# A change to a kernel

A Trainium2 kernel in Tile for eight cores. Each change is traced through the code before it is run; then its result is given, and at the end why.

## The inputs

From the reference program:

~~~python
kernel_name = 'mk_rec_standalone_d1_rec_r8_06926e'
_drawn_inputs = setup_float32
def setup_float32(seed: int=0):
    np.random.seed(seed)
    _w = jnp.asarray
    def _rec_inputs():
        import jax
        import jax.numpy as jnp
        _rk = jax.random.key(0)
        r_inputs = -0.000292821 + 1.00034 * jax.random.normal(jax.random.fold_in(_rk, 1), (1024, 32, 64), jnp.float32)
        return r_inputs
    r_inputs = _rec_inputs()
    def _L0_rec_setup():
        import jax, jax.numpy as jnp
        import numpy as np
        B, F_SIZE, DIM = (256, 32, 64)
        LAYER_SIZES = (128, 128)
        def _cin_forward(inputs, Ws, bs):
            batch, _, dim = inputs.shape
            x0 = inputs
            h = inputs
            finals = []
            n_layers = len(Ws)
            for i in range(n_layers):
                H = h.shape[1]
                M = x0.shape[1]
                z = jnp.einsum('bhd,bmd->bhmd', h, x0).reshape(batch, H * M, dim)
                out = jnp.einsum('bcd,oc->bod', z, Ws[i]) + bs[i][None, :, None]
                out = jax.nn.relu(out)
                size = Ws[i].shape[0]
                if i != n_layers - 1:
                    h = out[:, :size // 2, :]
                    finals.append(out[:, size // 2:, :])
                else:
                    finals.append(out)
            result = jnp.concatenate(finals, axis=1)
            return jnp.sum(result, axis=-1)
        key = jax.random.key(0)
        k1, k2, k3 = jax.random.split(key, 3)
        inputs = jax.random.normal(k1, (B, F_SIZE, DIM), dtype=jnp.float32)
        W0 = jax.random.normal(k2, (128, F_SIZE * F_SIZE), dtype=jnp.float32) * 0.03
        b0 = jnp.zeros((128,), dtype=jnp.float32)
        W1 = jax.random.normal(k3, (128, 64 * F_SIZE), dtype=jnp.float32) * 0.03
        b1 = jnp.zeros((128,), dtype=jnp.float32)
        return {'inputs': inputs, 'W0': W0, 'b0': b0, 'W1': W1, 'b1': b1}
    _L0_rec_all = _L0_rec_setup()
    _L0_rec_in = {k: v for k, v in _L0_rec_all.items() if k in ('W0', 'b0', 'W1', 'b1')}
    del _L0_rec_all
    return {'r_inputs': r_inputs, 'L0_rec_W0': _L0_rec_in['W0'], 'L0_rec_b0': _L0_rec_in['b0'], 'L0_rec_W1': _L0_rec_in['W1'], 'L0_rec_b1': _L0_rec_in['b1']}
def setup_float32(seed=0):
    import zlib
    import numpy as np
    out = dict(_drawn_inputs(seed))
    spreads = {'L0_rec_b0': (0.0, 0.1), 'L0_rec_b1': (0.0, 0.1)}
    factors = {}
    for name, (base, spread) in spreads.items():
        noise = np.random.default_rng([zlib.crc32(name.encode()), seed]).standard_normal(out[name].shape)
        drawn = base * np.exp(spread * noise) if base else spread * noise
        out[name] = jnp.asarray(drawn.astype(out[name].dtype))
    for name, factor in factors.items():
        out[name] = (out[name] * factor).astype(out[name].dtype)
    return out
def setup_inputs():
    return {k: jnp.asarray(v).astype(jnp.bfloat16) for k, v in setup_float32(0).items()}
~~~

## The kernel

This version passes the check below.

~~~python
from concourse import mybir
import concourse.bass as bass
BF = mybir.dt.bfloat16
F32 = mybir.dt.float32
AF = mybir.ActivationFunctionType
ALU = mybir.AluOpType
SG = 2048
NSG = 4
GROUPS = [(0, 512), (512, 512), (1024, 1024)] + [(1024 * k, 1024) for k in range(2, 7)] + [(7168, 512), (7680, 512)]
EARLY = 6144 // 64
def input_shard_spec():
    return {"r_inputs": (("core_a", "core_b", "hbm"), None, None)}
def kernel(tc, ins, outs):
    nc = tc.nc
    x, W0, b0, W1, b1 = (ins[k] for k in ("r_inputs", "L0_rec_W0", "L0_rec_b0", "L0_rec_W1", "L0_rec_b1"))
    out = outs[0]
    PS = bass.MemoryType.PSUM
    xd = nc.dram_tensor("xd", [48, 128, 64], BF)
    with (
        tc.tile_pool(name="const", bufs=1) as const,
        tc.tile_pool(name="xp", bufs=2) as xp,
        tc.tile_pool(name="ap", bufs=3) as apool,
        tc.tile_pool(name="zp", bufs=4) as zp,
        tc.tile_pool(name="ps", bufs=1, space=PS) as ps,
    ):
        def view(base, off, dims):
            return bass.AP(base.tensor, base.offset + off, [list(base.ap[0])] + [list(d) for d in dims])
        wh = const.tile([128, 48, 32], BF, name="wh")
        w1s = const.tile([128, 64, 32], BF, name="w1s")
        def stage(eng, lo, hi):
            return (lambda: eng.dma_start(out=xd[0:32, lo:hi, :], in_=x[lo:hi, :, :].rearrange("b m d -> m b d")),
                    lambda: eng.dma_start(out=xd[32:48, lo:hi, :], in_=x[lo:hi, 0:16, :].rearrange("b m d -> m b d")))
        stage(nc.sync, 0, 8)[0]()
        stage(nc.scalar, 0, 8)[1]()
        nc.sync.dma_start(out=wh[:, 0:32, :], in_=W0[:, :].rearrange("o (h m) -> o h m", m=32))
        for f in stage(nc.scalar, 8, 32):
            f()
        for f in stage(nc.gpsimd, 32, 64) + stage(nc.gpsimd, 64, 128):
            f()
        ones = const.tile([128, 128], BF, name="ones")
        ident = const.tile([128, 128], BF, name="ident")
        nc.vector.memset(ones[:], 1.0)
        nc.gpsimd.affine_select(out=ident[:], in_=ones[:], pattern=[[-1, 128]], base=0, channel_multiplier=1,
                                compare_op=ALU.is_equal, fill=0.0)
        flat = xd[:, :, :].rearrange("m b d -> m (b d)")
        def src(row, dims, n, col):
            return bass.AP(flat.tensor, flat.offset + row * 8192 + col, [[8192 * s, c] for s, c in dims] + [[1, n]])
        xt = {}
        def alloc_x(k):
            xt[k] = dict(S=xp.tile([128, 4, SG], BF, name="S"), U=xp.tile([128, SG], BF, name="U"),
                         D=xp.tile([128, 512], BF, name="D"), E=xp.tile([128, 512], BF, name="E"))
        def load_u(eng, k, lo, hi):
            for c in range(4):
                eng.dma_start(out=xt[k]["U"][32 * c:32 * c + 32, lo:hi], in_=src(0, [(1, 4), (4, 8)], hi - lo, SG * k + lo))
        def load_s(eng, k, lo, hi):
            for t in range(4):
                eng.dma_start(out=xt[k]["S"][:, t, lo:hi], in_=src(t, [(1, 16), (4, 8)], hi - lo, SG * k + lo))
        def load_de(eng, k):
            for name, row in (("D", 0), ("E", 16)):
                a = bass.AP(flat.tensor, flat.offset + row * 8192 + SG * k, [[512, 4], [8192, 32], [1, 512]])
                eng.dma_start(out=xt[k][name][:], in_=a)
        alloc_x(0)
        load_u(nc.scalar, 0, 0, 512)
        load_s(nc.sync, 0, 0, 512)
        load_de(nc.sync, 0)
        load_u(nc.sync, 0, 512, SG)
        load_s(nc.sync, 0, 512, SG)
        bias16 = const.tile([128, 2], BF, name="bias16")
        bias = const.tile([128, 2], F32, name="bias")
        nc.scalar.dma_start(out=bias16[:, 0:1], in_=b0[:].unsqueeze(1))
        nc.scalar.dma_start(out=bias16[:, 1:2], in_=b1[:].unsqueeze(1))
        nc.scalar.dma_start(out=w1s[:], in_=W1[:, :].rearrange("o (h m) -> o h m", m=32))
        alloc_x(1)
        load_u(nc.sync, 1, 0, SG)
        load_s(nc.sync, 1, 0, SG)
        load_de(nc.sync, 1)
        wm = const.tile([128, 32, 48], BF, name="wm")
        nc.vector.tensor_copy(wm[:, :, 0:32], wh[:, 0:32, :])
        nc.vector.tensor_copy(wm[:, :, 32:48], wh[:, 0:32, 0:16])
        nc.vector.tensor_copy(wh[:, 32:48, :], wh[:, 0:16, :])
        sp = const.tile([128, 4, 4, 32], BF, name="sp")
        whf = wh[:].rearrange("o h m -> o (h m)")
        wmf = wm[:].rearrange("o h m -> o (h m)")
        for t in range(4):
            nc.vector.tensor_tensor(sp[:, t].rearrange("o c (r a) -> o c r a", a=8), view(wmf, t, [[4, 4], [49, 4], [196, 8]]),
                                    view(whf, 32 * t, [[128, 4], [33, 4], [132, 8]]), op=ALU.add)
        nc.vector.tensor_scalar_mul(sp[:, 0, 0, :], sp[:, 0, 0, :], 0.5)
        spl = const.tile([128, 4, 32], BF, name="spl")
        nc.vector.tensor_copy(spl[:], view(wmf, 16, [[0, 4], [49, 32]]))
        nc.vector.tensor_copy(bias[:], bias16[:])
        l0 = const.tile([128, 5, 128], BF, name="l0")
        l1 = const.tile([128, 16, 128], BF, name="l1")
        wps = ps.tile([128, 512], F32, name="wps", tag="o10")
        for t in range(4):
            nc.tensor.matmul(wps[:, 128 * t:128 * t + 128], sp[:, t].rearrange("o c r -> o (c r)"), ident[:], start=True, stop=True)
        nc.scalar.copy(l0[:, 0:4, :], wps[:].rearrange("p (j o) -> p j o", o=128))
        wps2 = ps.tile([128, 128], F32, name="wps2", tag="o11")
        nc.tensor.matmul(wps2[:], spl[:].rearrange("o r s -> o (r s)"), ident[:], start=True, stop=True)
        nc.scalar.copy(l0[:, 4, :], wps2[:])
        w1d = const.tile([128, 64, 48], BF, name="w1d")
        nc.gpsimd.tensor_copy(w1d[:, :, 0:32], w1s[:])
        nc.gpsimd.tensor_copy(w1d[:, :, 32:48], w1s[:, :, 0:16])
        w1f = w1d[:].rearrange("o h m -> o (h m)")
        w1p = const.tile([128, 4, 4, 16, 8], BF, name="w1p")
        for i in range(4):
            nc.gpsimd.tensor_copy(w1p[:, i], view(w1f, 48 * i, [[1, 4], [193, 16], [4, 8]]))
            wq = ps.tile([128, 512], F32, name="wq", tag="o1%d" % i)
            for t in range(4):
                nc.tensor.matmul(wq[:, 128 * t:128 * t + 128], w1p[:, i, t].rearrange("o h m -> o (h m)"), ident[:], start=True, stop=True)
            nc.scalar.copy(l1[:, 4 * i:4 * i + 4, :], wq[:].rearrange("p (j o) -> p j o", o=128))
        s0 = const.tile([128, 128], F32, name="s0")
        s1 = const.tile([128, 128], F32, name="s1")
        def bcast(t, k):
            return t.unsqueeze(1).to_broadcast([128, k, t.shape[1]])
        acc0 = {}
        Aof = {}
        def left(k):
            zl = zp.tile([128, 512], BF, name="zl", tag="zl", bufs=2)
            nc.vector.tensor_mul(zl[:], xt[k]["D"][:], xt[k]["E"][:])
            acc0[k] = [ps.tile([128, 512], F32, name="o0%d" % r, tag="o0%d" % r) for r in range(4)]
            for r in range(4):
                nc.tensor.matmul(acc0[k][r][:], l0[32 * r:32 * r + 32, 4, :], zl[32 * r:32 * r + 32, :], start=True, stop=False)
        def layer0(g):
            c0, n = GROUPS[g]
            k, off = c0 // SG, c0 % SG
            S, U = xt[k]["S"], xt[k]["U"]
            o = acc0[k][off // 512:(off + n) // 512]
            z = zp.tile([128, 4, n], BF, name="z0", tag="z")
            for t in range(0, 4, 1024 // n):
                e = t + 1024 // n
                if e - t == 1:
                    nc.vector.tensor_mul(z[:, t, :], U[:, off:off + n], S[:, t, off:off + n])
                else:
                    nc.vector.tensor_mul(z[:, t:e, :], bcast(U[:, off:off + n], e - t), S[:, t:e, off:off + n])
            for t in range(4):
                for c in range(n // 512):
                    nc.tensor.matmul(o[c][:], l0[:, t, :], z[:, t, 512 * c:512 * c + 512], start=False, stop=(t == 3))
            hr = apool.tile([128, n], BF, name="hr", tag="hr")
            if g == 0:
                nc.vector.tensor_scalar(hr[0:64, :], o[0][0:64, :], bias[0:64, 0:1], 0.0, op0=ALU.add, op1=ALU.max)
                ho = apool.tile([128, n], BF, name="junk", tag="junk")
            else:
                ho = hr
            for j in range(n // 64):
                b = c0 // 64 + j
                nc.scalar.activation(ho[:, 64 * j:64 * j + 64], o[j // 8][:, 64 * (j % 8):64 * (j % 8) + 64], AF.Relu,
                                     bias=bias[:, 0:1], accum_out=s0[:, b:b + 1])
            A = []
            for i in range(4):
                a = apool.tile([128, n], BF, name="A%d" % i, tag="A%d" % i)
                nc.sync.dma_start(out=a[:], in_=hr[i:64:4, :].unsqueeze(1).to_broadcast([16, 8, n]))
                A.append(a)
            Aof[g] = A
        turn = [0]
        def layer1(g):
            c0, n = GROUPS[g]
            k, off = c0 // SG, c0 % SG
            S = xt[k]["S"]
            A = Aof.pop(g)
            nb = n // 512
            last = g == len(GROUPS) - 1
            o = []
            for c in range(nb):
                o.append(ps.tile([128, 512], F32, name="o1", tag="o1%d" % (turn[0] % 4)))
                turn[0] += 1
            junk = apool.tile([128, n], BF, name="junk", tag="junk")
            for i in range(4):
                z = zp.tile([128, 3, n], BF, name="z1", tag="z")
                zq = zp.tile([128, n], BF, name="zq", tag="zq", bufs=4)
                nc.gpsimd.tensor_mul(zq[:], A[i][:], S[:, 3, off:off + n])
                if g == 0:
                    for t in range(3):
                        nc.vector.tensor_mul(z[:, t, :], A[i][:], S[:, t, off:off + n])
                else:
                    nc.vector.tensor_mul(z[:], bcast(A[i][:], 3), S[:, 0:3, off:off + n])
                for t in range(4):
                    for c in range(nb):
                        rhs = (z[:, t, :] if t < 3 else zq[:])[:, 512 * c:512 * c + 512]
                        nc.tensor.matmul(o[c][:], l1[:, 4 * i + t, :], rhs, start=(i == 0 and t == 0), stop=(i == 3 and t == 3))
            nbat = n // 64
            na = nbat // 2 if last else nbat
            b = c0 // 64
            for j in range(na):
                nc.scalar.activation(junk[:, 64 * j:64 * j + 64], o[j // 8][:, 64 * (j % 8):64 * (j % 8) + 64], AF.Relu,
                                     bias=bias[:, 1:2], accum_out=s1[:, b + j:b + j + 1])
            if last:
                jf = const.tile([128, 4, 64], F32, name="jf")
                nc.vector.tensor_scalar(jf[:], o[0][:, 64 * na:512].rearrange("p (b d) -> p b d", d=64), bias[:, 1:2], 0.0,
                                        op0=ALU.add, op1=ALU.max)
                nc.vector.reduce_sum(s1[:, b + na:b + nbat], jf[:], axis=mybir.AxisListType.X)
        def ship(lo, hi):
            k = hi - lo
            s0b = const.tile([128, k], BF, name="s0b%d" % lo)
            s1b = const.tile([128, k], BF, name="s1b%d" % lo)
            fp = ps.tile([128, 192], F32, name="fp", tag="o00")
            mine = const.tile([k, 192], BF, name="mine%d" % lo)
            every = const.tile([k, 8, 192], BF, name="every%d" % lo)
            nc.vector.tensor_copy(s0b[64:128, :], s0[64:128, lo:hi])
            nc.tensor.matmul(fp[0:k, 0:64], s0b[64:128, :], ident[64:128, 64:128], start=True, stop=True)
            nc.vector.tensor_copy(s1b[:], s1[:, lo:hi])
            nc.tensor.matmul(fp[0:k, 64:192], s1b[:], ident[:], start=True, stop=True)
            nc.vector.tensor_copy(mine[:], fp[0:k, :])
            with tc.collective(replica_groups=[list(range(8))], shared_outs=[every[:]], sems=1) as cc:
                (recv,) = cc.sems
                cc.remote_dma_broadcast_einops(every[:], mine[:], remote_sem=recv, repeat="R p f -> S p R f")
                cc.wait_inc(recv, 16, acquire=[every[:]])
            nc.sync.dma_start(out=out.rearrange("(r p) f -> p r f", r=8)[lo:hi], in_=every[:])
        sgs = [[g for g, (c, n) in enumerate(GROUPS) if c // SG == k] for k in range(NSG)]
        def layer0_sg(k):
            left(k)
            for g in sgs[k]:
                layer0(g)
        layer0_sg(0)
        layer1(0)
        layer0_sg(1)
        for g in sgs[0][1:]:
            layer1(g)
        for k in range(1, NSG):
            if k + 1 < NSG:
                alloc_x(k + 1)
                load_u(nc.sync, k + 1, 0, SG)
                load_s(nc.sync, k + 1, 0, SG)
                load_de(nc.sync, k + 1)
                layer0_sg(k + 1)
            for g in sgs[k]:
                layer1(g)
            if k == 2:
                ship(0, EARLY)
        ship(EARLY, 128)
~~~

## The check

Each version is built for the chip and then run in the instruction-level simulator with its race detector on. The run must end, and the outputs must be finite and agree with the reference within bounds. A version can fail by a data race, a semaphore race, a deadlock, NaN or inf, wrong values, a read of memory that it has not written, or a refusal by the build. The simulator fills memory that was never written with NaN and refuses most reads of bytes that still belong to an earlier tile. Tile gives a tile its slot at its first write; tiles of one tag take their slots in the order in which the code first writes them, while other ready work may be reordered; a deadlock over slots is found when the kernel is built.

## Change 1, to the kernel above

~~~diff
--- before.py
+++ after.py
@@ -18,120 +18,120 @@
     xd = nc.dram_tensor("xd", [48, 128, 64], BF)
     with (
         tc.tile_pool(name="const", bufs=1) as const,
-        tc.tile_pool(name="xp", bufs=2) as xp,
+        tc.tile_pool(name="xp", bufs=3) as xp,
         tc.tile_pool(name="ap", bufs=3) as apool,
         tc.tile_pool(name="zp", bufs=4) as zp,
         tc.tile_pool(name="ps", bufs=1, space=PS) as ps,
     ):
         def view(base, off, dims):
             return bass.AP(base.tensor, base.offset + off, [list(base.ap[0])] + [list(d) for d in dims])
-        wh = const.tile([128, 48, 32], BF, name="wh")
-        w1s = const.tile([128, 64, 32], BF, name="w1s")
-        def stage(eng, lo, hi):
-            return (lambda: eng.dma_start(out=xd[0:32, lo:hi, :], in_=x[lo:hi, :, :].rearrange("b m d -> m b d")),
-                    lambda: eng.dma_start(out=xd[32:48, lo:hi, :], in_=x[lo:hi, 0:16, :].rearrange("b m d -> m b d")))
-        stage(nc.sync, 0, 8)[0]()
-        stage(nc.scalar, 0, 8)[1]()
-        nc.sync.dma_start(out=wh[:, 0:32, :], in_=W0[:, :].rearrange("o (h m) -> o h m", m=32))
-        for f in stage(nc.scalar, 8, 32):
-            f()
-        for f in stage(nc.gpsimd, 32, 64) + stage(nc.gpsimd, 64, 128):
-            f()
-        ones = const.tile([128, 128], BF, name="ones")
-        ident = const.tile([128, 128], BF, name="ident")
-        nc.vector.memset(ones[:], 1.0)
-        nc.gpsimd.affine_select(out=ident[:], in_=ones[:], pattern=[[-1, 128]], base=0, channel_multiplier=1,
-                                compare_op=ALU.is_equal, fill=0.0)
         flat = xd[:, :, :].rearrange("m b d -> m (b d)")
         def src(row, dims, n, col):
             return bass.AP(flat.tensor, flat.offset + row * 8192 + col, [[8192 * s, c] for s, c in dims] + [[1, n]])
         xt = {}
+        U = const.tile([128, 8192], BF, name="U")
         def alloc_x(k):
-            xt[k] = dict(S=xp.tile([128, 4, SG], BF, name="S"), U=xp.tile([128, SG], BF, name="U"),
-                         D=xp.tile([128, 512], BF, name="D"), E=xp.tile([128, 512], BF, name="E"))
-        def load_u(eng, k, lo, hi):
+            xt[k] = dict(S=xp.tile([128, 4, SG], BF, name="S"), D=xp.tile([128, 512], BF, name="D"),
+                         E=xp.tile([128, 512], BF, name="E"))
+        def stage_main(eng, lo, hi):
+            eng.dma_start(out=xd[0:32, lo:hi, :], in_=x[lo:hi, :, :].rearrange("b m d -> m b d"))
+        def stage_dup(eng, lo, hi):
+            eng.dma_start(out=xd[32:48, lo:hi, :], in_=x[lo:hi, 0:16, :].rearrange("b m d -> m b d"))
+        def load_u(eng, lo, hi):
             for c in range(4):
-                eng.dma_start(out=xt[k]["U"][32 * c:32 * c + 32, lo:hi], in_=src(0, [(1, 4), (4, 8)], hi - lo, SG * k + lo))
-        def load_s(eng, k, lo, hi):
-            for t in range(4):
-                eng.dma_start(out=xt[k]["S"][:, t, lo:hi], in_=src(t, [(1, 16), (4, 8)], hi - lo, SG * k + lo))
-        def load_de(eng, k):
+                eng.dma_start(out=U[32 * c:32 * c + 32, lo:hi], in_=src(0, [(1, 4), (4, 8)], hi - lo, lo))
+        def load_s(eng, lo, hi):
+            k = lo // SG
+            for t in range(4):
+                eng.dma_start(out=xt[k]["S"][:, t, lo - SG * k:hi - SG * k], in_=src(t, [(1, 16), (4, 8)], hi - lo, lo))
+        def load_de(eng, k, r0, r1):
             for name, row in (("D", 0), ("E", 16)):
-                a = bass.AP(flat.tensor, flat.offset + row * 8192 + SG * k, [[512, 4], [8192, 32], [1, 512]])
-                eng.dma_start(out=xt[k][name][:], in_=a)
-        alloc_x(0)
-        load_u(nc.scalar, 0, 0, 512)
-        load_s(nc.sync, 0, 0, 512)
-        load_de(nc.sync, 0)
-        load_u(nc.sync, 0, 512, SG)
-        load_s(nc.sync, 0, 512, SG)
+                a = bass.AP(flat.tensor, flat.offset + row * 8192 + SG * k + 512 * r0, [[512, r1 - r0], [8192, 32], [1, 512]])
+                eng.dma_start(out=xt[k][name][32 * r0:32 * r1, :], in_=a)
+        wh = const.tile([128, 48, 32], BF, name="wh")
+        w1s = const.tile([128, 64, 32], BF, name="w1s")
         bias16 = const.tile([128, 2], BF, name="bias16")
         bias = const.tile([128, 2], F32, name="bias")
-        nc.scalar.dma_start(out=bias16[:, 0:1], in_=b0[:].unsqueeze(1))
-        nc.scalar.dma_start(out=bias16[:, 1:2], in_=b1[:].unsqueeze(1))
-        nc.scalar.dma_start(out=w1s[:], in_=W1[:, :].rearrange("o (h m) -> o h m", m=32))
-        alloc_x(1)
-        load_u(nc.sync, 1, 0, SG)
-        load_s(nc.sync, 1, 0, SG)
-        load_de(nc.sync, 1)
-        wm = const.tile([128, 32, 48], BF, name="wm")
-        nc.vector.tensor_copy(wm[:, :, 0:32], wh[:, 0:32, :])
-        nc.vector.tensor_copy(wm[:, :, 32:48], wh[:, 0:32, 0:16])
-        nc.vector.tensor_copy(wh[:, 32:48, :], wh[:, 0:16, :])
-        sp = const.tile([128, 4, 4, 32], BF, name="sp")
-        whf = wh[:].rearrange("o h m -> o (h m)")
-        wmf = wm[:].rearrange("o h m -> o (h m)")
-        for t in range(4):
-            nc.vector.tensor_tensor(sp[:, t].rearrange("o c (r a) -> o c r a", a=8), view(wmf, t, [[4, 4], [49, 4], [196, 8]]),
-                                    view(whf, 32 * t, [[128, 4], [33, 4], [132, 8]]), op=ALU.add)
-        nc.vector.tensor_scalar_mul(sp[:, 0, 0, :], sp[:, 0, 0, :], 0.5)
-        spl = const.tile([128, 4, 32], BF, name="spl")
-        nc.vector.tensor_copy(spl[:], view(wmf, 16, [[0, 4], [49, 32]]))
-        nc.vector.tensor_copy(bias[:], bias16[:])
+        ones = const.tile([128, 128], BF, name="ones")
+        ident = const.tile([128, 128], BF, name="ident")
+        def prologue():
+            alloc_x(0)
+            stage_main(nc.sync, 0, 8)
+            stage_dup(nc.scalar, 0, 8)
+            nc.scalar.dma_start(out=wh[:, 0:32, :], in_=W0[:, :].rearrange("o (h m) -> o h m", m=32))
+            nc.vector.memset(ones[:], 1.0)
+            nc.gpsimd.affine_select(out=ident[:], in_=ones[:], pattern=[[-1, 128]], base=0, channel_multiplier=1,
+                                    compare_op=ALU.is_equal, fill=0.0)
+            nc.gpsimd.dma_start(out=bias16[:, 0:1], in_=b0[:].unsqueeze(1))
+            stage_main(nc.gpsimd, 8, 32)
+            stage_dup(nc.gpsimd, 8, 32)
+            nc.gpsimd.dma_start(out=w1s[:], in_=W1[:, :].rearrange("o (h m) -> o h m", m=32))
+            nc.gpsimd.dma_start(out=bias16[:, 1:2], in_=b1[:].unsqueeze(1))
+            stage_main(nc.gpsimd, 32, 64)
+            stage_dup(nc.gpsimd, 32, 64)
+            load_u(nc.scalar, 0, 512)
+            load_s(nc.sync, 0, 512)
+            load_de(nc.sync, 0, 0, 1)
         l0 = const.tile([128, 5, 128], BF, name="l0")
         l1 = const.tile([128, 16, 128], BF, name="l1")
-        wps = ps.tile([128, 512], F32, name="wps", tag="o10")
-        for t in range(4):
-            nc.tensor.matmul(wps[:, 128 * t:128 * t + 128], sp[:, t].rearrange("o c r -> o (c r)"), ident[:], start=True, stop=True)
-        nc.scalar.copy(l0[:, 0:4, :], wps[:].rearrange("p (j o) -> p j o", o=128))
-        wps2 = ps.tile([128, 128], F32, name="wps2", tag="o11")
-        nc.tensor.matmul(wps2[:], spl[:].rearrange("o r s -> o (r s)"), ident[:], start=True, stop=True)
-        nc.scalar.copy(l0[:, 4, :], wps2[:])
-        w1d = const.tile([128, 64, 48], BF, name="w1d")
-        nc.gpsimd.tensor_copy(w1d[:, :, 0:32], w1s[:])
-        nc.gpsimd.tensor_copy(w1d[:, :, 32:48], w1s[:, :, 0:16])
-        w1f = w1d[:].rearrange("o h m -> o (h m)")
-        w1p = const.tile([128, 4, 4, 16, 8], BF, name="w1p")
-        for i in range(4):
-            nc.gpsimd.tensor_copy(w1p[:, i], view(w1f, 48 * i, [[1, 4], [193, 16], [4, 8]]))
-            wq = ps.tile([128, 512], F32, name="wq", tag="o1%d" % i)
-            for t in range(4):
-                nc.tensor.matmul(wq[:, 128 * t:128 * t + 128], w1p[:, i, t].rearrange("o h m -> o (h m)"), ident[:], start=True, stop=True)
-            nc.scalar.copy(l1[:, 4 * i:4 * i + 4, :], wq[:].rearrange("p (j o) -> p j o", o=128))
+        def weights0():
+            wm = const.tile([128, 32, 48], BF, name="wm")
+            nc.vector.tensor_copy(wm[:, :, 0:32], wh[:, 0:32, :])
+            nc.vector.tensor_copy(wm[:, :, 32:48], wh[:, 0:32, 0:16])
+            nc.vector.tensor_copy(wh[:, 32:48, :], wh[:, 0:16, :])
+            sp = const.tile([128, 4, 4, 32], BF, name="sp")
+            whf = wh[:].rearrange("o h m -> o (h m)")
+            wmf = wm[:].rearrange("o h m -> o (h m)")
+            for t in range(4):
+                nc.vector.tensor_tensor(sp[:, t].rearrange("o c (r a) -> o c r a", a=8), view(wmf, t, [[4, 4], [49, 4], [196, 8]]),
+                                        view(whf, 32 * t, [[128, 4], [33, 4], [132, 8]]), op=ALU.add)
+            nc.vector.tensor_scalar_mul(sp[:, 0, 0, :], sp[:, 0, 0, :], 0.5)
+            spl = const.tile([128, 4, 32], BF, name="spl")
+            nc.vector.tensor_copy(spl[:], view(wmf, 16, [[0, 4], [49, 32]]))
+            wps = ps.tile([128, 512], F32, name="wps", tag="o10")
+            for t in range(4):
+                nc.tensor.matmul(wps[:, 128 * t:128 * t + 128], sp[:, t].rearrange("o c r -> o (c r)"), ident[:], start=True, stop=True)
+            nc.scalar.copy(l0[:, 0:4, :], wps[:].rearrange("p (j o) -> p j o", o=128))
+            wps2 = ps.tile([128, 128], F32, name="wps2", tag="o11")
+            nc.tensor.matmul(wps2[:], spl[:].rearrange("o r s -> o (r s)"), ident[:], start=True, stop=True)
+            nc.scalar.copy(l0[:, 4, :], wps2[:])
+        def weights1():
+            w1d = const.tile([128, 64, 48], BF, name="w1d")
+            nc.vector.tensor_copy(w1d[:, :, 0:32], w1s[:])
+            nc.vector.tensor_copy(w1d[:, :, 32:48], w1s[:, :, 0:16])
+            w1f = w1d[:].rearrange("o h m -> o (h m)")
+            w1p = const.tile([128, 4, 4, 16, 8], BF, name="w1p")
+            for i in range(4):
+                nc.gpsimd.tensor_copy(w1p[:, i], view(w1f, 48 * i, [[1, 4], [193, 16], [4, 8]]))
+                wq = ps.tile([128, 512], F32, name="wq", tag="o1%d" % (i % 2 + 2))
+                for t in range(4):
+                    nc.tensor.matmul(wq[:, 128 * t:128 * t + 128], w1p[:, i, t].rearrange("o h m -> o (h m)"), ident[:], start=True, stop=True)
+                nc.scalar.copy(l1[:, 4 * i:4 * i + 4, :], wq[:].rearrange("p (j o) -> p j o", o=128))
         s0 = const.tile([128, 128], F32, name="s0")
         s1 = const.tile([128, 128], F32, name="s1")
         def bcast(t, k):
             return t.unsqueeze(1).to_broadcast([128, k, t.shape[1]])
         acc0 = {}
         Aof = {}
-        def left(k):
+        def left(k, r0=0, r1=4):
+            if r0 == 0:
+                acc0[k] = [ps.tile([128, 512], F32, name="o0%d" % r, tag="o0%d" % r) for r in range(4)]
             zl = zp.tile([128, 512], BF, name="zl", tag="zl", bufs=2)
-            nc.vector.tensor_mul(zl[:], xt[k]["D"][:], xt[k]["E"][:])
-            acc0[k] = [ps.tile([128, 512], F32, name="o0%d" % r, tag="o0%d" % r) for r in range(4)]
-            for r in range(4):
+            nc.vector.tensor_mul(zl[0:32 * r1, :], xt[k]["D"][0:32 * r1, :], xt[k]["E"][0:32 * r1, :])
+            for r in range(r0, r1):
                 nc.tensor.matmul(acc0[k][r][:], l0[32 * r:32 * r + 32, 4, :], zl[32 * r:32 * r + 32, :], start=True, stop=False)
         def layer0(g):
             c0, n = GROUPS[g]
             k, off = c0 // SG, c0 % SG
-            S, U = xt[k]["S"], xt[k]["U"]
+            S = xt[k]["S"]
             o = acc0[k][off // 512:(off + n) // 512]
             z = zp.tile([128, 4, n], BF, name="z0", tag="z")
             for t in range(0, 4, 1024 // n):
                 e = t + 1024 // n
                 if e - t == 1:
-                    nc.vector.tensor_mul(z[:, t, :], U[:, off:off + n], S[:, t, off:off + n])
+                    nc.vector.tensor_mul(z[:, t, :], U[:, c0:c0 + n], S[:, t, off:off + n])
                 else:
-                    nc.vector.tensor_mul(z[:, t:e, :], bcast(U[:, off:off + n], e - t), S[:, t:e, off:off + n])
+                    nc.vector.tensor_mul(z[:, t:e, :], bcast(U[:, c0:c0 + n], e - t), S[:, t:e, off:off + n])
             for t in range(4):
                 for c in range(n // 512):
                     nc.tensor.matmul(o[c][:], l0[:, t, :], z[:, t, 512 * c:512 * c + 512], start=False, stop=(t == 3))
@@ -205,25 +205,54 @@
                 cc.remote_dma_broadcast_einops(every[:], mine[:], remote_sem=recv, repeat="R p f -> S p R f")
                 cc.wait_inc(recv, 16, acquire=[every[:]])
             nc.sync.dma_start(out=out.rearrange("(r p) f -> p r f", r=8)[lo:hi], in_=every[:])
-        sgs = [[g for g, (c, n) in enumerate(GROUPS) if c // SG == k] for k in range(NSG)]
-        def layer0_sg(k):
-            left(k)
-            for g in sgs[k]:
-                layer0(g)
-        layer0_sg(0)
-        layer1(0)
-        layer0_sg(1)
-        for g in sgs[0][1:]:
-            layer1(g)
-        for k in range(1, NSG):
-            if k + 1 < NSG:
-                alloc_x(k + 1)
-                load_u(nc.sync, k + 1, 0, SG)
-                load_s(nc.sync, k + 1, 0, SG)
-                load_de(nc.sync, k + 1)
-                layer0_sg(k + 1)
-            for g in sgs[k]:
-                layer1(g)
-            if k == 2:
-                ship(0, EARLY)
-        ship(EARLY, 128)
+        sched = tc.manual_schedule(engines={mybir.EngineType.PE, mybir.EngineType.DVE, mybir.EngineType.Activation,
+                                            mybir.EngineType.Pool, mybir.EngineType.SP})
+        with sched:
+            prologue()
+            weights0()
+            left(0, 0, 1)
+            load_u(nc.sync, 512, SG)
+            load_s(nc.sync, 512, 1024)
+            layer0(0)
+            nc.vector.tensor_copy(bias[:], bias16[:])
+            load_de(nc.sync, 0, 1, 4)
+            left(0, 1, 4)
+            layer0(1)
+            load_s(nc.sync, 1024, SG)
+            weights1()
+            layer1(0)
+            alloc_x(1)
+            load_u(nc.sync, SG, 2 * SG)
+            load_s(nc.sync, SG, 2 * SG)
+            load_de(nc.sync, 1, 0, 4)
+            stage_main(nc.gpsimd, 64, 128)
+            stage_dup(nc.gpsimd, 64, 128)
+            layer0(2)
+            layer1(1)
+            left(1)
+            layer0(3)
+            alloc_x(2)
+            load_u(nc.sync, 2 * SG, 4 * SG)
+            load_s(nc.sync, 2 * SG, 3 * SG)
+            load_de(nc.sync, 2, 0, 4)
+            layer0(4)
+            layer1(2)
+            left(2)
+            layer0(5)
+            layer1(3)
+            layer0(6)
+            alloc_x(3)
+            load_s(nc.sync, 3 * SG, 4 * SG)
+            load_de(nc.sync, 3, 0, 4)
+            layer1(4)
+            left(3)
+            layer0(7)
+            layer1(5)
+            layer0(8)
+            layer1(6)
+            layer0(9)
+            layer1(7)
+            ship(0, EARLY)
+            layer1(8)
+            layer1(9)
+            ship(EARLY, 128)
~~~

### Trace

1. Diff, in order.
   - `xp` goes from 2 to 3 buffers. `U` moves from `xp` into one const tile `[128, 8192]`.
   - Staging splits into `stage_main` and `stage_dup`. `load_u` and `load_s` take absolute columns, and `load_de` takes a row range `r0:r1`.
   - `prologue()` gathers the staging of batches 0-64, the `W0`, `W1`, `b0` and `b1` loads and `ident`. The `bias16` loads go to the gpsimd queue.
   - `weights0()` and `weights1()` wrap the weight building. The `wq` tags become `o12`/`o13`, and the `w1d` copies go to vector.
   - The line `nc.vector.tensor_copy(bias[:], bias16[:])` leaves the weight block and reappears in the driver.
   - `left` takes `r0, r1`. `layer0` indexes `U` by `c0`.
   - The driver becomes a flat list under `tc.manual_schedule` over five engines.

2. Staging against loads. Is any `xd` column read before its writer in program order? The prologue stages batches 0-8, 8-32 and 32-64, which are columns 0-4096. `load_u(nc.sync, 512, SG)` reads columns 512-2048 (batches 8-32). `load_u(nc.sync, SG, 2 * SG)` reads batches 32-64. `stage_main(nc.gpsimd, 64, 128)` and its dup stand before `load_u(nc.sync, 2 * SG, 4 * SG)`, which reads batches 64-128. Every writer is earlier, so Tile has the dependency to track.

3. `load_de` ranges. For k=0, r0=0, r1=1, the source starts at column 0 with dims `[512, 1], [8192, 32], [1, 512]`, giving 32 partitions into `D[0:32]`. With r0=1, r1=4 it starts at column 512, giving 96 partitions into `D[32:128]`. Row 16 plus 31 is 47, inside the 48 rows. Shapes agree.

4. `left` in two parts. Does `left(0, 0, 1)` read missing D rows? It multiplies `[0:32]`, loaded by the prologue, then runs only r=0. `left(0, 1, 4)` multiplies `[0:128]` after `load_de(nc.sync, 0, 1, 4)`, into a fresh `zl`, and runs r=1..3 with `start=True` in banks `o01`-`o03`. Group 0 uses `acc0[0][0]` only, and group 1 uses `acc0[0][1]`, opened before `layer0(1)`. Each bank is opened before it is accumulated into.

5. U and S for the early groups. `layer0(0)` reads `U[:, 0:512]` and `S[:, t, 0:512]`, both loaded in the prologue. `layer0(1)` reads columns 512-1024, covered by `load_u(512, SG)` and `load_s(512, 1024)`. `layer0(2)` reads 1024-2048, after `load_s(nc.sync, 1024, SG)`. `layer0(9)` reads `U[:, 7680:8192]`, loaded with `2 * SG`..`4 * SG`. All closed.

6. Slots. `xp` has three: k=0,1,2 fill them, and k=3 reuses k=0's S. The last reader of that S is `layer1(2)`, issued before `alloc_x(3)`. The A tags have three buffers: after `layer0(4)`, groups 2, 3 and 4 are live, and `layer1(2)` precedes `layer0(5)`. Banks `o00`-`o03` are reused by `left(1)` after `layer0(2)`, by `left(2)` after `layer0(4)` and by `left(3)` after `layer0(6)`; each follows the old readers. No slot cycle appears.

7. PSUM tags of `weights1`. `wq` alternates `o12`, `o13`; i=2 waits for the i=0 scalar copy, which stands earlier. `layer1(0)` then starts `o10`, after the `wps` copy. The Trainium skill's PSUM page says GpSimd cannot touch PSUM; the gpsimd ops here read `w1f` and write `w1p`, both SBUF. Legal.

8. Space. Per partition: S 3 x 16 KiB, U 16, D/E 6, z 32, zl 2, zq 8, `apool` 6 tags x 3 x 2 = 36, and constants around 35. That is roughly 183 KiB, well below the skill's SBUF figure of about 208 KiB.

9. `ship(0, EARLY)` needs s0 and s1 columns 0-95, i.e. groups 0-6. `layer1(6)` and `layer1(7)` both precede it. `fp` takes `o00`, whose last use is `layer0(7)`'s activation. Closed.

10. `bias`, whose copy was moved. Who writes it before its first read? The old code ran `nc.vector.tensor_copy(bias[:], bias16[:])` before `wps`, ahead of every layer. The new `weights0()` lacks it: after `spl` comes `wps` directly. `prologue()` writes only `bias16`. The driver reads:
    `layer0(0)`
    `nc.vector.tensor_copy(bias[:], bias16[:])`
    Inside `layer0(0)`, the g == 0 branch issues `nc.vector.tensor_scalar(hr[0:64, :], o[0][0:64, :], bias[0:64, 0:1], 0.0, ...)`, and eight activations then take `bias=bias[:, 0:1]`.

11. Could the schedule save it? Tile's dependencies follow trace order: a read traced before the write has no earlier writer, and the later copy becomes a write after read, held behind the readers. On vector, the `tensor_scalar` also stands ahead of the copy. The copy therefore cannot run first under any schedule consistent with those dependencies. Could `bias` hold data from elsewhere? It is a const tile of its own name with a single writer, so its bytes have never been written when `layer0(0)` reads them. The 0.0 and max in the same instruction do not remove that read.

12. Could another class come earlier? Work ahead of `layer0(0)` is the staging and loads, `weights0` and `left(0, 0, 1)`; steps 2-5 closed all but `weights0`, whose code the change only wraps, less the `bias` copy. The unwritten read is certain. NaN in `hr` would only be its consequence, and a build-time complaint about a tile with no slot would concern the same read.

13. Forecast: the first fault met is `layer0(0)` reading `bias` one line before its only writer, on every schedule. The other hunks hold up. A read of never-written memory is expected.

Verdict before the run: it reads memory that it has not written, or goes out of bounds (chance of passing: 4 in 100).

### Result

The version read memory that it had not written, or went out of bounds.

~~~text
concourse.bass_interp.WorkerFailure: Worker process crashed during simulation: 1 (exit code 1), 2 (exit code 1), 3 (exit code 1), 4 (exit code 1), 5 (exit code 1), 6 (exit code 1), 7 (exit code 1), 8 (exit code 1)
Worker 1 raised RuntimeError: Attempt to read data for sbuf tensor bias_113 (id: 10) accessed memory that's uninitialized
(The other workers' errors are in this exception's `raised`, and on stderr.)
~~~

## Trying a fix

Steps 10 and 11 already found this fault: the message's `bias_113` is the const tile `bias`, uninitialized because `layer0(0)` reads it before the driver's only copy from `bias16`. Workers 1 to 8 all fail, as every core runs the same order. The copy has to precede `layer0(0)`.

~~~diff
--- before.py
+++ after.py
@@ -214,6 +214,6 @@
             load_u(nc.sync, 512, SG)
             load_s(nc.sync, 512, 1024)
+            nc.vector.tensor_copy(bias[:], bias16[:])
             layer0(0)
-            nc.vector.tensor_copy(bias[:], bias16[:])
             load_de(nc.sync, 0, 1, 4)
             left(0, 1, 4)
~~~

Both columns of `bias16` are loaded in `prologue()`, so the copy has its data and every `bias` read now follows a writer. Vector waits for two DMAs from the gpsimd queue, none of which needs the later vector work, so no cycle arises. No tile or space is added. The first fault stopped the run early, so a race or wrong value later in the manual order, including the two `ship` calls, remains the main risk. Chance of passing: 88 in 100.

The patched version passed the check.

The run confirms that with the copy ahead of `layer0(0)` the rewritten driver passes; the patched version was not run on a chip. It cures the fault and keeps the whole change. By the code, it adds some order: the group's first multiplies now stand behind the copy, which also waits for `b1`, a column that `layer1(0)` is first to read. Copying column 0 just before the `tensor_scalar`, and column 1 before `layer1(0)`, would avoid that, but no run shown tried it.

## Why change 1 failed

The rule, from the check's statement, is that bytes must be written before they are read. The passing kernel copied `bias` among the weight work, before any layer, so each reader had its writer ahead of it.

A chip would be harmed too: by the code, layer 0's first group would add whatever bytes SBUF held there instead of `b0`.

The trace in hindsight. Step 10 decided the case by listing where `bias` is written and read; step 11 closed the escapes by ordering. The outcome was reached by the right cause.

Step 8's "6 tags x 3 x 2 = 36" holds: `hr`, `junk` and `A0` to `A3` are six tags of three 2 KiB slots, which is 36 KiB. Its "constants around 35" is a fair estimate. `wh` 3, `w1s` 4, `wm` 3, `w1d` 6, `w1p` 4, `l1` 4, `l0` 1.25, `sp` 1, `jf` 1 and two `every` tiles of 3 KiB each already make 33.25; the two `mine` tiles, `spl`, `ones`, `ident`, `s0`, `s1` and the s0b/s1b pieces bring that to about 36.3 KiB. The total stays far below 208 KiB.

The passing run of the patched version, which adds no tile, bears out the trace's view that slots and space suffice.

To carry over. When a driver is rewritten as a flat order and a small setup copy moves out of a setup block, list every reader of its destination and check that the copy is issued before the first of them, including reads inside helper functions.
